# A change to a kernel

A Trainium2 kernel in raw Bass. Each change is traced through the code before it is run; then its result is given, and at the end why.

## The inputs

From the reference program:

~~~python
kernel_name = 'mk_gnn_ffn_d1_gnn_r64_75e456'
~~~

The reference program's inputs, by name, type and shape:

~~~text
x: float32 [10000, 1024]
src: int32 [5000]
dst: int32 [5000]
L0_gnn_rms_w: float32 [1024]
L0_gnn_W_down: float32 [1024, 256]
L0_gnn_Wl: float32 [256, 256]
L0_gnn_Wr: float32 [256, 256]
L0_gnn_att: float32 [4, 64]
L0_gnn_W_up: float32 [256, 1024]
L0_ffn_expert_tokens: float32 [8, 1024]
L0_ffn_W1: float32 [8, 1024, 64]
L0_ffn_b1: float32 [8, 64]
L0_ffn_W2: float32 [8, 64, 64]
L0_ffn_b2: float32 [8, 64]
L0_ffn_W3: float32 [8, 64, 1024]
L0_ffn_b3: float32 [8, 1024]
~~~

## The kernel

This version passes the check below. Parts that the changes do not touch are left out, as marked.

~~~python
from contextlib import ExitStack
import concourse.bass as bass
from concourse import mybir
N, D = 10000, 1024
E = 5000
HID, H = 256, 4
HD = HID // H
NE, EH = 8, 64
P, J = 125, 4
G = P * J
NG = N // G
KD = D // 128
KH = HID // 128
MF = NE * EH // 128
HALF = 512
NC = E // P
# ... lines 17 to 19 left out
CB = 4
NB = NC // CB
SPLIT = 112
LN_EPS, RMS_EPS = 1e-5, 1e-6
SLOPE = 0.2
TABLE = N + E // 2
CPG = NC // NG
MAPW = 100
HV = HID + H
FAR = -1.0e38
PAIRS = NE * NE
CAP = 10240
TT = 256
# ... lines 33 to 39 stand in the diff
SENT = 520
F32, F32R, BF16, I32 = mybir.dt.float32, mybir.dt.float32r, mybir.dt.bfloat16, mybir.dt.int32
ALU = mybir.AluOpType
ACT = mybir.ActivationFunctionType
AX = mybir.AxisListType
def wait(engine, sem, value):
    if isinstance(value, int) and value <= 0:
        return
    engine.wait_ge(sem, value)
def build(nc, x, src, dst, rms_w, w_down, wl, wr, att, w_up, tok, w1, b1, w2, b2, w3, b3, out):
    ctx = ExitStack()
    with ctx:
        origin = (nc.sbuf_base + 31) // 32 * 32
        def put(name, shape, dt, at):
            return nc.alloc_sbuf_tensor_at(name, shape, dt, offset=origin + at)
        def run_of(at, *items):
            made = []
            for name, shape, dt in items:
                made.append(put(name, shape, dt, at))
                size = 2 if dt == BF16 else 4
                for n in shape[1:]:
                    size *= n
                at += (size + 31) // 32 * 32
            return (*made, at)
        def sem(name):
            return ctx.enter_context(nc.semaphore(name))
        psum = ctx.enter_context(nc.psum_tensor("psum", [128, 8 * HALF], F32))
        bank = [psum[:, HALF * i:HALF * (i + 1)] for i in range(8)]
        table = nc.dram_tensor("node_table", [TABLE, 2 * HID], F32)
        where_from = nc.dram_tensor("where_from", [N, 1], I32)
        rows_x1 = nc.dram_tensor("rows_x1", [N, ROW], F32)
# ... lines 71 to 106 left out
        (ident, b3_hl, sel_t, b1p, b2p, b_raw, tile_tab, at1) = run_of(
            at0,
            ("ident", [128, 128], F32), ("b3_hl", [128, D], F32R), ("sel_t", [128, NE, NE], F32),
            ("b1p", [128, NE, NE], F32), ("b2p", [128, NE, NE], F32), ("b_raw", [128, 2, NE], F32),
            ("tile_tab", [1, 4, NT], I32))
# ... lines 112 to 117 left out
        xt_hi, xt_lo, _ = run_of(at1, ("xt_hi", [128, KD, TT], F32R), ("xt_lo", [128, KD, TT], F32R))
        w2_tab, at3 = run_of(at2, ("w2_tab", [128, SLOTS, 2 * EH], F32R))
        w2_raw = put("w2_raw", [128, SLOTS, 2 * EH], F32, at2)
        (ax, axn, axt_hi, axt_lo, ht_hi, ht_lo, trow, wd_hi, wd_lo, wlr_hi, wlr_lo, a_end) = run_of(
            at2,
            ("ax", [P, 2, J * D], F32), ("axn", [P, 2, J, D], F32),
# ... lines 124 to 128 left out
        wd_raw = put("wd_raw", [128, KD, HID], F32, a_end - 2 * KH * 2 * HID * 4 - KD * HID * 4)
        wlr_raw = put("wlr_raw", [128, KH, 2 * HID], F32, a_end - KH * 2 * HID * 4)
        (idx_rows, idx_f, tok_rows, b3_raw, b3_hi, b3_lo, own_rows, sc_t, sentinel, before_raw, ones_raw,
         rest_raw, bcap_i, p_i, setup_end) = run_of(
            at1,
            ("idx_rows", [2 * NC, 3, P + 1], I32), ("idx_f", [2 * NC, 3, P + 1], F32), ("tok_rows", [NE, D], F32),
            ("b3_raw", [2 * NE, D], F32), ("b3_hi", [2 * NE, D], F32R), ("b3_lo", [2 * NE, D], F32),
            ("own_rows", [MAPW, N // MAPW], I32), ("sc_t", [128, G], F32), ("sentinel", [128, SENT], I32),
            ("before_raw", [P, P], F32), ("ones_raw", [128, 128], F32), ("rest_raw", [P, P], F32),
            ("bcap_i", [P, PAIRS], I32), ("p_i", [P, 1], I32))
        assert setup_end <= at2
        xls, xld, dst_row, at4 = run_of(
            at2, ("xls", [P + 1, NC, HV], F32), ("xld", [P, NC, HID], F32), ("dst_row", [P + 1, E], I32))
        td, msg, at5 = run_of(
            at4, ("td", [P, TD, CG, 2 * HID], F32), ("msg", [P, 2, 2, CG, HID], F32))
        zmat, _ = run_of(at5, ("zmat", [P, NC, NC], F32))
        wup_t, b_end = run_of(at5, ("wup_t", [128, KD, HID], F32))
# ... lines 146 to 154 stand in the diff
            ("cx1", [P, J, ROW], F32), ("cx2", [P, J, ROW], F32), ("agg", [P, 2, J, HID], F32),
            ("aggt_hi", [128, 2, KH, G], F32R), ("aggt_lo", [128, 2, KH, G], F32R))
        at_cx0 = (nc.sbuf_usable_end - origin - J * ROW * 4) // 32 * 32
        cx = [put("cx0", [P, J, ROW], F32, at_cx0), cx1, cx2]
        xb, xn0, w3_raw, st_w1, st_w2, st_w3, r_end = run_of(
# ... lines 160 to 168 stand in the diff
            sem("raw_idx"), sem("raw_small"), sem("raw_wa"), sem("raw_wlr"), sem("raw_wc"))
        raw_dst_row, raw_w2 = sem("raw_dst_row"), sem("raw_w2")
# ... lines 171 to 183 left out
        b_zsel, b_v, b_l, b_lsb = sem("b_zsel"), sem("b_v"), sem("b_l"), sem("b_lsb")
        b_sb, b_num, b_den, b_self, b_out = sem("b_sb"), sem("b_num"), sem("b_den"), sem("b_self"), sem("b_out")
        wd_split, wlr_split, b_flags = sem("wd_split"), sem("wlr_split"), sem("b_flags")
        b_sum, b_slope = sem("b_sum"), sem("b_slope")
        b_mask, carry_put, w1_split_v = sem("b_mask"), sem("carry_put"), sem("w1_split_v")
        map_copied, map_put, map_loaded = sem("map_copied"), sem("map_put"), sem("map_loaded")
        rows_stored = [sem("rows_stored0"), sem("rows_stored1")]
# ... lines 191 to 198 left out
        cleared = sem("cleared")
        c_atp, c_ahi, c_alo, c_scm, c_up, c_upv = (
            sem("c_atp"), sem("c_ahi"), sem("c_alo"), sem("c_scm"), sem("c_up"), sem("c_upv"))
        c_bn, c_aggr, c_var, c_rstd, c_nb = sem("c_bn"), sem("c_aggr"), sem("c_var"), sem("c_rstd"), sem("c_nb")
        c_score, c_route, c_oh = sem("c_score"), sem("c_route"), sem("c_oh")
        c_rk1, c_prod, c_rk2, c_slot = sem("c_rk1"), sem("c_prod"), sem("c_rk2"), sem("c_slot")
        w2_hi, w2_lo = sem("w2_hi"), sem("w2_lo")
# ... lines 206 to 212 stand in the diff
            sem("r_xn"), sem("r_tp"), sem("r_hi"), sem("r_lo"), sem("r_h1"), sem("r_g1"), sem("r_h1hi"),
            sem("r_h1lo"))
# ... lines 215 to 220 left out
        t_g = table[0:N, :].rearrange("(g p j) d -> g p (j d)", p=P, j=J)
        t_half = table[:, :].rearrange("n (a d) -> (n a) d", a=2)
        t_edge = t_half[2 * N:2 * N + E, :].rearrange("(p c) d -> p c d", p=P)
        T_A, S_A, H_A, X_A = bank[0:3], bank[3], bank[4:6], bank[6:8]
        BANK_A = [0, 1, 2, 0, 1, 2, 0, 1]
        BACK_A = [1, 1, 4, 2, 2, 2, 2, 2]
        UP, T_C, SC, RK = bank[0:4], bank[4:6], bank[6], bank[7]
# ... lines 228 to 233 stand in the diff
        def messages(par):
            return psum[0:P, 2 * CG * HID * par:2 * CG * HID * (par + 1)].rearrange(
                "p (k c d) -> p k c d", k=2, c=CG)
        WP0, WPIECES = 4, 2 * KH + KD
        def weight_piece(n):
            if n < 2 * KH:
                k, cols = n // 2, slice(HALF * (n % 2), HALF * (n % 2 + 1))
# ... lines 241 to 251 left out
        def pairs(engine, body, peeled=1):
            for g in range(2 * peeled):
                body(g, g % 2)
            with engine.Fori(peeled, NG // 2 - 1) as i:
# ... lines 256 to 259 left out
        def has(g, more):
            return not isinstance(g, int) or 0 <= g + more < NG
        @block.sync
        def _(sp):
            def load_x(g, par):
                wait(sp, a_xn, J * (g - 1))
                sp.dma_start(ax[0:SPLIT, par, :], x_g[g, 0:SPLIT, :]).then_inc(ax_loaded[par], 16)
                sp.dma_start(ax[SPLIT:P, par, :], x_g[g, SPLIT:P, :]).then_inc(ax_loaded[par], 16)
# ... lines 268 to 305 left out
            sp.dma_start(from_idx[:, :, :],
                         where_from[0:N, :].rearrange("(g p j) a -> p g (j a)", p=P, j=J)).then_inc(map_loaded, 16)
# ... lines 308 to 318 left out
            def load_cx(g):
                for rows in (slice(0, SPLIT), slice(SPLIT, P)):
                    sp.dma_start(cx[g % 3][rows, :, 0:D],
                                 x_g[g, rows, :].rearrange("p (j d) -> p j d", j=J)).then_inc(cx_loaded[g % 3], 16)
            sp.wait_ge(b_lsb, 2)
            sp.dma_start(xls[P:P + 1, :, :], carry[:, :]).then_inc(carry_put, 16)
# ... lines 325 to 344 stand in the diff
                                 ).then_inc(x1_put[b], 16)
            for g in range(NG):
# ... lines 347 to 354 left out
            def load_list(t):
                off = sp.value_load(tile_tab[0:1, 0, t:t + 1], min_val=0, max_val=(PAIRS + 1) * CAP - TT)
                if t >= NI:
                    sp.wait_ge(rows_out[(t - NI) % NR], 32 * ((t - NI) // NR + 1))
                wait(sp, idx_loaded[t % 2], 16 * (t // 2))
                sp.dma_start(idx_in[:, t % NI, :],
                             lists[bass.ds(off, TT), :].rearrange("(p s) a -> p (s a)", s=NS)
                             ).then_inc(idx_loaded[t % 2], 16)
            def upper_w2(t):
# ... lines 364 to 366 left out
                sp.dma_start(w2_part(t, 1).bitcast(F32),
                             w2_tab[EH:2 * EH, bass.ds(slot, 1), :].rearrange("p a (v k) -> p (a v) k", v=2).bitcast(F32)
                             ).then_inc(w2_up, 16)
            def load_w3(t):
                for a in range(2):
                    slot = sp.value_load(tile_tab[0:1, 1 + a, t:t + 1], min_val=0, max_val=SLOTS - 1)
                    if a == 0:
                        wait(sp, r_w3lo, t - N3 + 1)
                        wait(sp, w3_in, 32 * t)
                    sp.dma_start(w3_raw[EH * a:EH * (a + 1), t % N3, :],
                                 w3[bass.ds(slot + a, 1), :, :].rearrange("e h n -> (e h) n")).then_inc(w3_in, 16)
            sp.wait_ge(r_tab, 1)
# ... lines 379 to 382 left out
            for b in range(3):
                sp.wait_ge(x1_put[b], 32 * ((NG - b + 2) // 3))
# ... lines 385 to 391 stand in the diff
            load_list(AHEAD + 1)
            for t in range(NT):
                if t + 1 < NT:
                    upper_w2(t + 1)
                if t + N3 < NT:
                    load_w3(t + N3)
                if t + AHEAD + 2 < NT:
                    load_list(t + AHEAD + 2)
            for b in range(NR):
                sp.wait_ge(rows_out[b], 32 * ((NT - b + NR - 1) // NR))
        @block.gpsimd
        def _(pool):
            pool.memset(idx_rows[:, :, :], -1)
            pool.memset(tok_st[:, :, :].bitcast(F32), 0.0)
            pool.memset(ident[:, :], 0.0).then_inc(consts, 1)
            pool.wait_ge(consts, 1)
            pool.affine_select(out=ident[:, :], in_=ident[:, :], compare_op=ALU.not_equal, fill=1.0, base=0,
# ... lines 409 to 411 left out
            pool.iota(own_rows[:, :], [[2, N // MAPW]], base=0, channel_multiplier=2 * N // MAPW)
            pool.iota(row_of_edge[:, :], [[1, NC]], base=2 * N, channel_multiplier=NC)
            pool.iota(scat_idx[:, 0:1], [[0, 1]], base=N, channel_multiplier=1)
            pool.memset(sentinel[:, :], 1 << 24).then_inc(setup_p, 1)
            pool.wait_ge(setup_p, 2)
            pool.dma_start(where_from[0:N, :].rearrange("(p i) a -> p (i a)", p=MAPW), own_rows[:, :]
# ... lines 418 to 448 left out
            def body(g, par):
# ... lines 450 to 457 left out
                pool.tensor_copy(row_now[:, :], row_of_edge[:, bass.ds(CPG * g, CPG)]).then_inc(map_copied, 1)
# ... lines 459 to 474 left out
            for b in range(NBG):
# ... lines 476 to 479 left out
                for q in range(CG):
                    c = CG * b + q
                    pool.indirect_dma_start(
                        out=xls[0:P, c, 0:HID], out_offset=None, in_=t_half[0:2 * N, :],
                        in_offset=bass.IndirectOffsetOnAxis(ap=src_idx[:, c:c + 1], axis=0)
                    ).then_inc(gathered[t], 16)
                    pool.indirect_dma_start(
                        out=td[:, t, q, :], out_offset=None, in_=table[0:N, :],
                        in_offset=bass.IndirectOffsetOnAxis(ap=dst_idx[:, c:c + 1], axis=0)
# ... lines 489 to 491 left out
            def gather_rows(g):
                wait(pool, c_atp, KH * (g - 1))
                for j in range(J):
                    pool.indirect_dma_start(
                        out=agg[:, g % 2, j, :], out_offset=None, in_=t_half,
                        in_offset=bass.IndirectOffsetOnAxis(ap=from_idx[:, g, j:j + 1], axis=0)
                    ).then_inc(agg_loaded[g % 2], 16)
            def rstd_c(g):
                pool.wait_ge(c_var, g + 1)
                pool.tensor_tensor(cx[g % 3][:, :, D], var[:, g % 2, :], neg_half[:, :], ALU.pow
                                   ).then_inc(c_rstd, 1)
            def enlist(g):
# ... lines 504 to 506 left out
                for j in range(J):
                    pool.indirect_dma_start(
                        out=lists[:, :], out_offset=bass.IndirectOffsetOnAxis(ap=slot[:, g % 2, j:j + 1], axis=0),
                        in_=tok_id[:, g, j:j + 1], in_offset=None).then_inc(list_put[g % 2], 16)
            def lower_w2_table():
                pool.wait_ge(w2_hi, 1)
                pool.tensor_tensor(w2_tab[:, :, EH:2 * EH], w2_raw[:, :, EH:2 * EH], w2_tab[:, :, 0:EH].bitcast(F32),
# ... lines 514 to 520 stand in the diff
                if g >= 1:
                    rstd_c(g - 1)
                if g + 2 < NG:
                    gather_rows(g + 2)
                if g >= 1:
                    enlist(g - 1)
                if g == S0 + 1:
                    lower_w2_table()
# ... lines 529 to 550 stand in the diff
                pool.wait_ge(r_w3hi, t + 1)
                pool.tensor_tensor(st_w3[:, t % N3, 1, :], w3_raw[:, t % N3, :], st_w3[:, t % N3, 0, :].bitcast(F32),
                                   ALU.subtract).then_inc(r_w3lo, 1)
            def put_rows(t):
                b = t % NR
                pool.wait_ge(r_res, 4 * (t + 1))
                if t + NX < NT:
                    clear_rows(t + NX)
                wait(pool, rows_out[b], 32 * (t // NR))
                for s in range(NS):
# ... lines 561 to 572 stand in the diff
            for t in range(2, AHEAD):
                take_rows(t)
            for t in range(NT):
# ... lines 576 to 583 left out
        def _(act):
            def norm(g, par, j):
                act.wait_ge(a_nb, g + 1)
                wait(act, a_tp, KD * (g - 1))
                act.activation(axn[:, par, j, :], ax[:, par, D * j:D * (j + 1)], ACT.Identity,
                               bias=nbias[:, par, j:j + 1], scale=rstd[:, par, j:j + 1]).then_inc(a_xn, 1)
            def high(g, k):
# ... lines 591 to 593 left out
                act.activation(axt_hi[:, k % 4, :], T_A[BANK_A[k]][:, 0:G], ACT.Copy).then_inc(a_hi, 1)
            def body(g, par):
                norms = {5: (0,), 6: (1,), 7: (2, 3)} if isinstance(g, int) and g == 0 else {j + 2: (j,) for j in range(J)}
# ... lines 597 to 603 left out
                for m in range(KH):
                    act.wait_ge(a_mm, KD * (g + 1))
                    wait(act, a_lr, J * (g - 1))
                    act.activation(ht_hi[:, par, m, :], H_A[m][:, 0:G], ACT.Copy).then_inc(a_hhi, 1)
                act.wait_ge(a_sc, g + 1)
                wait(act, a_sct, g)
                act.activation(sc_t[:, :], S_A[:, 0:G], ACT.Copy).then_inc(a_scp, 1)
# ... lines 611 to 617 left out
            def empty_lr(g, par, j):
                act.wait_ge(a_lr, J * g + j + 1)
                wait(act, t_stored[par], 16 * (g - par))
                act.activation(trow[:, par, 2 * HID * j:2 * HID * (j + 1)], X_A[0][0:P, :],
                               ACT.Copy).then_inc(a_ev_s, 1)
            def store_table(g, par):
                act.wait_ge(a_ev_s, 2 * (g + 1))
                act.wait_ge(a_ev_v, 2 * (g + 1))
                act.dma_start(t_g[g, 0:SPLIT, :], trow[0:SPLIT, par, :]).then_inc(t_stored[par], 16)
                act.dma_start(t_g[g, SPLIT:P, :], trow[SPLIT:P, par, :]).then_inc(t_stored[par], 16)
# ... lines 628 to 630 left out
            act.activation(tok_st[:, :, 0:NE], tok_t, ACT.Copy).then_inc(tok_split, 1)
# ... lines 632 to 636 left out
            act.activation(wlr_hi[:, :, :], wlr_raw[:, :, :], ACT.Copy).then_inc(wlr_split, 1)
            pairs(act, body, 2)
            store_table(NG - 2, 0)
            for half in range(2):
# ... lines 641 to 644 left out
                for rows in (slice(0, SPLIT), slice(SPLIT, P)):
                    act.dma_start(t_g[NG - 1, rows, columns], trow[rows, 1, columns]).then_inc(t_stored[1], 16)
            def split_piece(b):
                if b == WP0:
                    act.wait_ge(raw_wc, 16 * (1 + KD))
                hi, _, raw = weight_piece(b - WP0)
                act.activation(hi, raw, ACT.Copy).then_inc(b_split_s, 1)
            def body_b(b, t):
# ... lines 653 to 660 left out
                act.activation(xld[:, bass.ds(CG * b, CG), :], td[:, t, :, 0:HID], ACT.Copy).then_inc(b_xld, 1)
                act.wait_ge(b_sum, b + 1)
                wait(act, b_red, 2 * (b - 1))
                act.activation(msg[:, t % 2, :, :, :], messages(t % 2), ACT.Copy, scale=SLOPE).then_inc(b_slope, 1)
# ... lines 665 to 668 left out
            with act.Fori(0, NB) as b:
                for q in range(CB):
                    for h in range(H):
                        piece = xld[:, bass.ds(CB * b + q, 1), HD * h:HD * (h + 1)].rearrange("p c d -> p (c d)")
                        last = act.activation(piece, piece, ACT.Copy,
                                              scale=pexp[:, 1, h, bass.ds(CB * b + q, 1)])
                last.then_inc(b_self, 1)
            def split_agg(g):
                for m in range(KH):
                    act.wait_ge(c_atp, KH * g + m + 1)
                    wait(act, c_up, 8 * (g - 1))
                    act.activation(aggt_hi[:, g % 2, m, :], T_C[m][:, 0:G], ACT.Copy).then_inc(c_ahi, 1)
            split_agg(0)
            for g in range(NG):
                if g + 1 < NG:
                    split_agg(g + 1)
                if g == S0:
# ... lines 686 to 692 stand in the diff
                    act.activation(xn[s][:, :], xb[:, b, s, 0:D], ACT.Identity, bias=xb[:, b, s, D + 1:D + 2],
                                   scale=xb[:, b, s, D:D + 1]).then_inc(r_xn, 1)
            def high_r(t, q):
                act.wait_ge(r_tp, 4 * t + q + 1)
                wait(act, r_h1, 4 * (t - 1) + q + 1)
                act.activation(xt_hi[:, 2 * q:2 * q + 2, :].rearrange("p k n -> p (k n)"), T_R[q % 2], ACT.Copy
                               ).then_inc(r_hi, 1)
            def gelu_1(t, pair):
                act.wait_ge(r_h1, 4 * (t + 1))
                wait(act, r_h1lo, t)
                act.activation(gl1[:, :], H1[:, 0:TT], ACT.Gelu, bias=b1_of(pair)).then_inc(r_g1, 1)
                act.wait_ge(r_g1, t + 1)
                wait(act, r_h2, t)
                act.activation(h1_hi[:, :], gl1[:, :], ACT.Copy).then_inc(r_h1hi, 1)
            def gelu_2(t, pair):
                act.wait_ge(r_h2, t + 1)
                wait(act, r_h2lo, t)
                act.activation(gl2[:, :], H2[:, 0:TT], ACT.Gelu, bias=b2_of(pair)).then_inc(r_g2, 1)
                act.wait_ge(r_g2, t + 1)
                wait(act, r_y, 4 * (t - 1))
                act.activation(h2_hi[:, t % 2, :], gl2[:, :], ACT.Copy).then_inc(r_h2hi, 1)
            def b1_of(pair):
                return b1p[:, :, :].rearrange("p i j -> p (i j)")[:, bass.ds(pair, 1)]
            def b2_of(pair):
                return b2p[:, :, :].rearrange("p i j -> p (i j)")[:, bass.ds(pair, 1)]
            def choose(t, pair):
                wait(act, r_y, 4 * (t - 1))
                act.activation(sel_st[:, t % 2, :],
                               sel_t[:, :, :].rearrange("p i j -> p (i j)")[:, bass.ds(pair, 1)].broadcast_to([128, 128]),
                               ACT.Copy).then_inc(r_sel, 1)
            def pair_of(t):
                return act.value_load(tile_tab[0:1, 3, t:t + 1], min_val=0, max_val=PAIRS - 1)
            def upper_w3(t):
# ... lines 726 to 734 stand in the diff
            high_r(0, 1)
            for t in range(NT):
# ... lines 737 to 750 left out
        def _(dve):
            def bn(g, par, piece, src_tile, done):
                j, n = piece // 2, piece % 2
                dve.bn_stats(stat[:, j, 6 * n:6 * n + 6],
                             src_tile[:, HALF * n:HALF * (n + 1)]).then_inc(done, 1)
            def moments(g, par, bn_sem, aggr_sem, var_sem, scale, shift):
# ... lines 757 to 771 left out
            def bn_a(g, par, piece):
                if isinstance(g, int) and g == 0:
                    if piece % 2 == 0:
                        dve.wait_ge(first_loaded[piece // 2], 32)
# ... lines 776 to 780 left out
            dve.tensor_tensor(summing[:, :], ident[:, 0:NE], ident[:, NE:2 * NE], ALU.add).then_inc(consts_v, 1)
# ... lines 782 to 865 left out
            def score_part(g):
                dve.wait_ge(a_sct, g + 1)
                dve.wait_ge(a_sig, g + 1)
                dve.tensor_tensor(s0[:, bass.ds(g, 1), :, :].rearrange("p a j e -> p (a j) e"),
                                  S_A[0:P, 0:J * NE].rearrange("p (j e) -> p j e", j=J),
                                  sig[:, bass.ds(g, 1), :].rearrange("p a j -> p (a j)").unsqueeze(2)
                                  .broadcast_to([P, J, NE]), ALU.mult).then_inc(a_s0, 1)
# ... lines 873 to 935 left out
            def sum_scores(b, t):
                if 0 <= b - WP0 < WPIECES:
                    split_low(b)
                if b == WP0 - 1:
                    dve.wait_ge(tok_tp, 2)
                    dve.scalar_tensor_tensor(tok_c[:, :, :], bank[4][:, 0:NE].unsqueeze(1).broadcast_to([128, KD, NE]),
                                             -1.0 / D, tok_c[:, :, :], ALU.mult, ALU.add).then_inc(tok_centred, 1)
# ... lines 943 to 949 left out
                rows = msg[:, par, :, :, :].rearrange("p k c d -> p (k c) d")
# ... lines 951 to 963 left out
            for q in range(2):
                dve.wait_ge(b_max_t, q + 1)
                dve.tensor_copy(max_t[:, q, :], bank[q][0:2 * NC, 0:P]).then_inc(b_max, 1)
# ... lines 967 to 1005 left out
            for kind in range(2):
                dve.wait_ge(b_back, 2)
                dve.tensor_tensor(pe_pair[:, kind, :, :], pe_pair[:, kind, :, :],
                                  bank[2][0:P, 0:H * NC].rearrange("p (h c) -> p h c", h=H),
                                  ALU.subtract).then_inc(b_max, 1)
            dve.wait_ge(b_exp, 1)
            dve.tensor_copy(xls[0:P, :, HID:HV], pexp[:, 0, :, :].rearrange("p h c -> p c h"))
            def weigh(b):
                rows = xls[0:P, bass.ds(CB * b, CB), 0:HID].rearrange("p c (h d) -> p c h d", h=H)
                dve.tensor_tensor(rows, rows,
                                  pexp[:, 0, :, bass.ds(CB * b, CB)].rearrange("p h c -> p c h").unsqueeze(3)
# ... lines 1017 to 1030 stand in the diff
            dve.tensor_copy(carry[:, :], bank[4][0:NC, 0:HV]).then_inc(b_lsb, 1)
            def finish(b, par):
                sums = psum[0:P, 4 * HALF * par:4 * HALF * (par + 1)].rearrange("p (q n) -> p q n", q=CB)
                own = pexp[:, 1, :, bass.ds(CB * b, CB)].rearrange("p h c -> p c h")
                rows = xld[:, bass.ds(CB * b, CB), :]
                by_head = rows.rearrange("p q (h d) -> p q h d", h=H)
                dve.wait_ge(b_num, b + 1)
                dve.scalar_tensor_tensor(tot[:, :, :], sums[:, :, HID:HV], 1e-16, own, ALU.add, ALU.add
                                         ).then_inc(b_den, 1)
                dve.wait_ge(b_self, b + 1)
# ... lines 1041 to 1053 stand in the diff
                for par in range(2):
                    finish(2 * i + par, par)
# ... lines 1056 to 1065 stand in the diff
                dve.wait_ge(c_ahi, KH * g + m + 1)
                dve.tensor_tensor(aggt_lo[:, g % 2, m, :], T_C[m][:, 0:G], aggt_hi[:, g % 2, m, :].bitcast(F32),
                                  ALU.subtract).then_inc(c_alo, 1)
            def residual(g, u):
# ... lines 1070 to 1072 left out
                dve.wait_ge(c_up, 8 * g + u + 1)
                piece = cx[g % 3][:, j, HALF * n:HALF * (n + 1)]
                dve.tensor_tensor(piece, piece, UP[u % 4][0:P, :], ALU.add).then_inc(c_upv, 1)
# ... lines 1076 to 1080 left out
            def bias_c(g):
                dve.wait_ge(c_rstd, g + 1)
                dve.scalar_tensor_tensor(cx[g % 3][:, :, D + 1], mv[:, g % 2, :, 0], -1.0, cx[g % 3][:, :, D],
                                         ALU.mult, ALU.mult).then_inc(c_nb, 1)
            own = score[:, :, :].unsqueeze(3).broadcast_to([P, J, NE, NE])
            other = score[:, :, :].unsqueeze(2).broadcast_to([P, J, NE, NE])
# ... lines 1087 to 1095 left out
            def break_ties(g):
                dve.wait_ge(c_route, 7 * g + 2)
                dve.tensor_tensor(ties[:, :, :, :], ties[:, :, :, :],
                                  tie[:, :, :].unsqueeze(1).broadcast_to([P, J, NE, NE]), ALU.mult).then_inc(c_route, 1)
# ... lines 1100 to 1108 left out
            def both(g):
                dve.wait_ge(c_route, 7 * g + 6)
                dve.tensor_tensor(ties[:, :, :, :], sel[:, :, :].unsqueeze(3).broadcast_to([P, J, NE, NE]),
                                  sel[:, :, :].unsqueeze(2).broadcast_to([P, J, NE, NE]), ALU.mult).then_inc(c_route, 1)
# ... lines 1113 to 1131 left out
            for g in range(NG):
                more = g + 1 < NG
# ... lines 1134 to 1210 left out
            dve.tensor_copy(tile_tab[:, :, :], SC[0:1, 0:4 * 128].rearrange("a (q t) -> a q t", q=4)[:, :, 0:NT]
                            ).then_inc(r_tab, 1)
# ... lines 1213 to 1224 left out
                dve.tensor_tensor(h2_lo[:, t % 2, :], gl2[:, :], h2_hi[:, t % 2, :].bitcast(F32), ALU.subtract
                                  ).then_inc(r_h2lo, 1)
# ... lines 1227 to 1233 stand in the diff
            def second_of(t):
                return dve.value_load(tile_tab[0:1, 2, t:t + 1], min_val=0, max_val=SLOTS - 1)
            def stage_w1(t, a, e):
                wait(dve, r_h1, 4 * (t - 1))
                dve.tensor_copy(
                    st_w1[:, t % 2, :, :, EH * a:EH * (a + 1)].rearrange("p v k h -> p (v k) h"),
                    w1_tab[:, bass.ds(e + a, 1), :, :, :].rearrange("p e v k h -> p (e v k) h")).then_inc(r_w1, 1)
            def lower_w2(t, e):
                wait(dve, r_h2, t - 1)
                dve.tensor_copy(w2_part(t, 0),
                                w2_tab[0:EH, bass.ds(e, 1), :].rearrange("p a (v k) -> p (a v) k", v=2)
                                ).then_inc(r_w2, 1)
# ... lines 1246 to 1258 stand in the diff
            for t in range(NT):
                more = t + 1 < NT
                low_r(t, 2)
                low_r(t, 3)
                if more:
# ... lines 1264 to 1270 left out
                if more:
# ... lines 1272 to 1281 left out
        def _(pe):
# ... lines 1283 to 1314 left out
            def left_right(g, par, j):
# ... lines 1316 to 1321 left out
                for m in range(KH):
                    rows = slice(P * j, P * (j + 1))
# ... lines 1324 to 1406 left out
            for q in range(2):
                pe.transpose(bank[q][0:2 * NC, 0:P], pexp[:, 0, 2 * q:2 * q + 2, :].rearrange("p h c -> p (h c)"),
                             ident[0:P, 0:P]).then_inc(b_max_t, 1)
            pe.wait_ge(b_flags, 3)
            pe.wait_ge(b_tip, 1)
            for n, columns in enumerate((tips[:, :, :].rearrange("p a q -> p (a q)"), chunk_flags[:, 0, :],
                                         chunk_flags[:, 1, :])):
                last = pe.transpose(bank[2][0:H, 2 * NC * n:2 * NC * (n + 1)], columns, ident[0:2 * NC, 0:2 * NC])
            last.then_inc(b_max_t, 1)
            pe.wait_ge(b_tip, 3)
            pe.transpose(bank[3][0:2 * NC, 0:H], carried[:, 0, 0:2 * NC], ident[0:H, 0:H])
            pe.transpose(bank[3][0:2 * NC, H:2 * H], carried[:, 1, 1:2 * NC + 1], ident[0:H, 0:H]
                         ).then_inc(b_max_t, 1)
            pe.wait_ge(b_carried, 6)
            for q in range(2):
                pe.transpose(bank[2][0:P, 2 * NC * q:2 * NC * (q + 1)], max_t[:, q, :],
                             ident[0:2 * NC, 0:2 * NC]).then_inc(b_back, 1)
            pe.wait_ge(b_mask, 3)
            for c in range(NC):
                pe.wait_ge(b_v, c // CB + 1)
                last = pe.matmul(bank[3][0:NC, 0:HV], zmat[:, c, :], xls[0:P, c, :], start=c == 0,
# ... lines 1428 to 1430 left out
            pe.matmul(bank[4][0:NC, 0:HV], earlier[:, :], lsb[:, :], start=True, stop=True,
                      skip_group_check=True).then_inc(b_l, 1)
            def segment_sums(b, par):
# ... lines 1434 to 1449 stand in the diff
                    wait(pe, c_alo, KH * (g - 1) + m + 1)
                    for j in range(J):
                        last = pe.transpose(T_C[m][:, P * j:P * (j + 1)], agg[:, g % 2, j, 128 * m:128 * (m + 1)],
                                            ident[0:P, 0:P])
                    last.then_inc(c_atp, 1)
            def scores(g):
                pe.wait_ge(c_alo, KH * (g + 1))
                wait(pe, c_score, g)
                for j in range(J):
                    rows = slice(P * j, P * (j + 1))
                    for m in range(KH):
                        last = product(SC[0:P, NE * j:NE * (j + 1)],
                                       (aggt_hi[:, g % 2, m, rows], aggt_lo[:, g % 2, m, rows]),
                                       (m2_hi[:, m, :], m2_lo[:, m, :]), m == 0, m == KH - 1)
                last.then_inc(c_scm, 1)
            def up(g, u):
                wait(pe, c_upv, 8 * g + u - 3)
                j, n = u // 2, u % 2
                for m in range(KH):
                    rows, cols = slice(P * j, P * (j + 1)), slice(HALF * n, HALF * (n + 1))
                    last = product(UP[u % 4][0:P, :], (aggt_hi[:, g % 2, m, rows], aggt_lo[:, g % 2, m, rows]),
                                   (wup_hi[:, m, cols], wup_lo[:, m, cols]), m == 0, m == KH - 1)
                last.then_inc(c_up, 1)
# ... lines 1473 to 1517 left out
            def turn_r(t, q):
                wait(pe, r_lo, 4 * t + q - 1)
                if q == 0:
                    pe.wait_ge(r_xn, NS * (t + 1))
# ... lines 1522 to 1542 left out
            def down(t, u):
# ... lines 1544 to 1550 left out
                rows = slice(128 * s, 128 * (s + 1))
# ... lines 1552 to 1593 left out
~~~

## The check

Each version is built for the chip and then run in the instruction-level simulator with its race detector on. The run must end, and the outputs must be finite and agree with the reference within bounds. A version can fail by a data race, a semaphore race, a deadlock, NaN or inf, wrong values, a read of memory that it has not written, or a refusal by the build. The simulator fills memory that was never written with NaN and refuses most reads of bytes that still belong to an earlier tile.

## Change 1, to the kernel above

~~~diff
--- before.py
+++ after.py
@@ -33,7 +33,7 @@
 NS = TT // 128
 NT = (N + NE * (NE - 1) // 2 * (TT - 1)) // TT
 NX, NI, AHEAD = 8, 16, 5
-NOLD, NR, N3 = 4, 4, 3
+NR, N3 = 4, 3
 ROW = D + 8
 SLOTS = NE - 1
 LAST_PAIR = (NE - 2) * NE + NE - 1
@@ -146,9 +146,9 @@
         max_t, seg, tips, tip_row, carried, carried_t, _ = run_of(
             at4, ("max_t", [2 * NC, 2, P], F32), ("seg", [2 * NC, 2, 2, P], F32), ("tips", [2 * NC, 2, 2], F32),
             ("tip_row", [H, 3, 2 * NC], F32), ("carried", [H, 2, 2 * NC + 1], F32), ("carried_t", [2 * NC, 2, H], F32))
-        (smat, tot, rden, lsb, carry, _) = run_of(
+        (smat, tot, rden, lsb, carry, sums_end) = run_of(
             at4,
-            ("smat", [P + 1, 2, CB, P], F32), ("tot", [P, CB, H], F32),
+            ("smat", [P + 1, NC - 2 * CB, P], F32), ("tot", [P, CB, H], F32),
             ("rden", [P, CB, H], F32), ("lsb", [NC, HV], F32), ("carry", [NC, HV], F32))
         (cx1, cx2, agg, aggt_hi, aggt_lo, c_end) = run_of(
             at3,
@@ -160,9 +160,9 @@
             at3,
             ("xb", [128, NX, NS, ROW], F32), ("xn0", [128, D], F32), ("w3_raw", [128, N3, D], F32),
             ("st_w1", [128, 2, 2, KD, 128], F32R), ("st_w2", [128, 2, 2, 128], F32R), ("st_w3", [128, N3, 2, D], F32R))
-        tail = put("tail", [128, NOLD * NS * ROW], F32, at3)
         xn = [xn0, xn1]
         assert c_end <= at_cx0 and edges_end + NI * NS * 4 <= at0 and xn_end <= at0, (c_end, at_cx0, edges_end, xn_end, at0)
+        assert sums_end <= at_cx0
         assert origin + max(a_end, b_end, r_end) <= nc.sbuf_usable_end, (a_end, b_end, r_end, nc.sbuf_usable_end - origin)
         consts = sem("consts")
         raw_idx, raw_small, raw_wa, raw_wlr, raw_wc = (
@@ -206,7 +206,7 @@
         turns = sem("turns")
         r_col, r_row, r_tab = sem("r_col"), sem("r_row"), sem("r_tab")
         idx_loaded = [sem(f"idx_loaded{b}") for b in range(2)]
-        r_clear = sem("r_clear")
+        r_clear, far_zero = sem("r_clear"), sem("far_zero")
         rows_in = [sem(f"rows_in{b}") for b in range(NR)]
         rows_out = [sem(f"rows_out{b}") for b in range(NR)]
         r_xn, r_tp, r_hi, r_lo, r_h1, r_g1, r_h1hi, r_h1lo = (
@@ -228,6 +228,8 @@
         T_R, H1, H2, Y = bank[0:2], bank[2], bank[3], bank[4:8]
         ranks = RK[0:P, 0:J * PAIRS].rearrange("p (j b) -> p j b", j=J)
         x1_g = rows_x1[:, :].rearrange("(g p j) d -> g p (j d)", p=P, j=J)
+        def rows_of(t):
+            return (t + NX // 2) % NX
         def w2_part(t, a):
             return st_w2[EH * a:EH * (a + 1), t % 2, :, EH * a:EH * (a + 1)]
         S0 = 3
@@ -325,20 +327,20 @@
             load_cx(0)
             def store_rows(b, par):
                 sp.wait_ge(b_out, b + 1)
-                sp.dma_start(t_edge[:, bass.ds(CB * b, CB), :], xld[:, bass.ds(CB * b, CB), :]
-                             ).then_inc(rows_stored[par], 16)
+                for rows in (slice(0, SPLIT), slice(SPLIT, P)):
+                    sp.dma_start(t_edge[rows, bass.ds(CB * b, CB), :], xld[rows, bass.ds(CB * b, CB), :]
+                                 ).then_inc(rows_stored[par], 16)
             with sp.Fori(0, NB // 2) as i:
                 for par in range(2):
                     store_rows(2 * i + par, par)
             for par in range(2):
-                sp.wait_ge(rows_stored[par], 16 * (NB // 2))
-            sp.wait_ge(cleared, 1)
+                sp.wait_ge(rows_stored[par], 32 * (NB // 2))
             load_cx(1)
             load_cx(2)
             def store_x1(g):
                 sp.wait_ge(c_nb, g + 1)
                 if g < 3:
-                    sp.wait_ge(cleared, 2)
+                    sp.wait_ge(cleared, 1)
                 b = g % 3
                 for rows in (slice(0, SPLIT), slice(SPLIT, P)):
                     sp.dma_start(x1_g[g, rows, :], cx[b][rows, :, :].rearrange("p j d -> p (j d)")
@@ -385,7 +387,7 @@
             load_w3(0)
             load_w3(1)
             sp.wait_ge(w2_lo, 1)
-            sp.wait_ge(cleared, 3)
+            sp.wait_ge(cleared, 2)
             upper_w2(0)
             load_w3(2)
             load_list(AHEAD)
@@ -514,7 +516,7 @@
                                    ALU.subtract).then_inc(w2_lo, 1)
             pool.wait_ge(map_loaded, 16)
             for par in range(2):
-                pool.wait_ge(rows_stored[par], 16 * (NB // 2))
+                pool.wait_ge(rows_stored[par], 32 * (NB // 2))
             gather_rows(0)
             gather_rows(1)
             for g in range(NG):
@@ -529,22 +531,20 @@
             rstd_c(NG - 1)
             enlist(NG - 1)
             def clear_rows(t):
-                pool.memset(xb[:, t % NX, :, D:D + 2], 0.0).then_inc(r_clear, 1)
+                pool.memset(xb[:, rows_of(t), :, D:D + 2], 0.0).then_inc(r_clear, 1)
             def take_rows(t):
                 b = t % NR
                 if t >= NX:
                     pool.wait_ge(rows_out[(t - NX) % NR], 32 * ((t - NX) // NR + 1))
                 wait(pool, rows_in[b], 32 * (t // NR))
                 pool.wait_ge(idx_loaded[t % 2], 16 * (t // 2 + 1))
-                if t < NOLD:
-                    pool.wait_ge(r_clear, t + 1)
-                elif t < NX:
-                    pool.wait_ge(cleared, 4)
+                if t < NX:
+                    pool.wait_ge(far_zero, t + 1)
                 else:
-                    pool.wait_ge(r_clear, NOLD + t - NX + 1)
+                    pool.wait_ge(r_clear, t - NX + 1)
                 for s in range(NS):
                     pool.indirect_dma_start(
-                        out=xb[:, t % NX, s, :], out_offset=None, in_=rows_x1[:, :],
+                        out=xb[:, rows_of(t), s, :], out_offset=None, in_=rows_x1[:, :],
                         in_offset=bass.IndirectOffsetOnAxis(ap=idx_in[:, t % NI, s:s + 1], axis=0),
                         bounds_check=N - 1, oob_is_err=False).then_inc(rows_in[b], 16)
             def lower_w3(t):
@@ -561,12 +561,10 @@
                     pool.indirect_dma_start(
                         out=out[:, :],
                         out_offset=bass.IndirectOffsetOnAxis(ap=idx_in[:, t % NI, s:s + 1], axis=0),
-                        in_=xb[:, t % NX, s, 0:D], in_offset=None, bounds_check=N - 1, oob_is_err=False
+                        in_=xb[:, rows_of(t), s, 0:D], in_offset=None, bounds_check=N - 1, oob_is_err=False
                     ).then_inc(rows_out[b], 16)
             for b in range(3):
                 pool.wait_ge(x1_put[b], 32 * ((NG - b + 2) // 3))
-            for t in range(NOLD):
-                clear_rows(t)
             take_rows(0)
             take_rows(1)
             lower_w3(0)
@@ -686,7 +684,7 @@
                     act.wait_ge(raw_w2, 16 * 2)
                     act.activation(w2_tab[:, :, 0:EH], w2_raw[:, :, EH:2 * EH], ACT.Copy).then_inc(w2_hi, 1)
             def norm_r(t):
-                b = t % NX
+                b = rows_of(t)
                 act.wait_ge(rows_in[t % NR], 32 * (t // NR + 1))
                 wait(act, r_tp, 4 * t)
                 for s in range(NS):
@@ -726,9 +724,18 @@
                 act.wait_ge(w3_in, 32 * (t + 1))
                 wait(act, r_y, 4 * (t - N3 + 1))
                 act.activation(st_w3[:, t % N3, 0, :], w3_raw[:, t % N3, :], ACT.Copy).then_inc(r_w3hi, 1)
-            act.wait_ge(r_tab, 1)
+            def zero_rows(t):
+                act.activation(xb[:, rows_of(t), :, :].rearrange("p s d -> p (s d)"),
+                               ident[:, 0:1].broadcast_to([128, NS * ROW]), ACT.Copy, scale=0.0).then_inc(far_zero, 1)
+            act.activation(b_raw[:, 0, 0:1], ident[:, 0:1], ACT.Gelu)
+            act.wait_ge(c_up, 8 * NG)
+            for t in range(NX // 2):
+                zero_rows(t)
             for b in range(3):
                 act.wait_ge(x1_put[b], 32 * ((NG - b + 2) // 3))
+            for t in range(NX // 2, NX):
+                zero_rows(t)
+            act.wait_ge(r_tab, 1)
             upper_w3(0)
             norm_r(0)
             high_r(0, 0)
@@ -1017,14 +1024,13 @@
                                   .broadcast_to([P, CB, H, HD]), ALU.mult).then_inc(b_v, 1)
             with dve.Fori(0, NB) as b:
                 weigh(b)
-            def same_segment(b, par):
-                wait(dve, b_num, b - 1)
-                dve.tensor_tensor(smat[:, par, :, :],
+            def same_segment(b, at):
+                dve.tensor_tensor(smat[:, bass.ds(CB * at, CB), :],
                                   dst_row[:, bass.ds(CB * P * b, CB * P)].rearrange("p (c e) -> p c e", c=CB),
                                   dst_col[:, bass.ds(CB * b, CB)].unsqueeze(2).broadcast_to([P + 1, CB, P]),
                                   ALU.is_equal).then_inc(b_sb, 1)
-            same_segment(0, 0)
-            same_segment(1, 1)
+            with dve.Fori(0, NB - 2) as b:
+                same_segment(b, b)
             dve.wait_ge(b_l, 1)
             dve.tensor_copy(lsb[:, :], bank[3][0:NC, 0:HV]).then_inc(b_lsb, 1)
             dve.wait_ge(b_l, 2)
@@ -1041,13 +1047,12 @@
                 dve.tensor_tensor(rows, sums[:, :, 0:HID], rows, ALU.add).then_inc(b_den, 1)
                 dve.wait_ge(b_den, 3 * b + 1)
                 dve.reciprocal(rden[:, :, :], tot[:, :, :]).then_inc(b_den, 1)
-                if has_batch(b, 2):
-                    same_segment(b + 2, par)
+                if isinstance(b, int) and b == 1:
+                    same_segment(NB - 2, 0)
+                    same_segment(NB - 1, 1)
                 dve.wait_ge(b_den, 3 * b + 3)
                 dve.tensor_tensor(by_head, by_head, rden[:, :, :].unsqueeze(3).broadcast_to([P, CB, H, HD]),
                                   ALU.mult).then_inc(b_out, 1)
-            def has_batch(b, more):
-                return not isinstance(b, int) or b + more < NB
             for par in range(2):
                 finish(par, par)
             with dve.Fori(1, NB // 2 - 1) as i:
@@ -1056,10 +1061,8 @@
             for par in range(2):
                 finish(NB - 2 + par, par)
             for par in range(2):
-                dve.wait_ge(rows_stored[par], 16 * (NB // 2))
-            dve.memset(tail[96:128, :], 0.0).then_inc(cleared, 1)
+                dve.wait_ge(rows_stored[par], 32 * (NB // 2))
             dve.memset(cx[0][:, :, D + 2:ROW], 0.0)
-            dve.wait_ge(cleared, 1)
             dve.memset(cx[1][:, :, D + 2:ROW], 0.0)
             dve.memset(cx[2][:, :, D + 2:ROW], 0.0).then_inc(cleared, 1)
             def low_agg(g, m):
@@ -1227,7 +1230,7 @@
             def result(t, u):
                 s, n = u // 2, u % 2
                 dve.wait_ge(r_y, 4 * t + u + 1)
-                piece = xb[:, t % NX, s, HALF * n:HALF * (n + 1)]
+                piece = xb[:, rows_of(t), s, HALF * n:HALF * (n + 1)]
                 dve.scalar_tensor_tensor(piece, Y[u], 0.5, piece, ALU.mult, ALU.add).then_inc(r_res, 1)
             def first_of(t):
                 return dve.value_load(tile_tab[0:1, 1, t:t + 1], min_val=0, max_val=SLOTS - 1)
@@ -1246,13 +1249,12 @@
             for b in range(3):
                 dve.wait_ge(x1_put[b], 32 * ((NG - b + 2) // 3))
             dve.memset(st_w2[:, :, :, :].bitcast(F32), 0.0).then_inc(cleared, 1)
-            dve.memset(xb[:, NOLD:NX, :, :], 0.0).then_inc(cleared, 1)
             dve.wait_ge(r_tab, 1)
             e = first_of(0)
             stage_w1(0, 0, e)
             stage_w1(0, 1, second_of(0))
             dve.wait_ge(w2_lo, 1)
-            dve.wait_ge(cleared, 3)
+            dve.wait_ge(cleared, 2)
             lower_w2(0, e)
             low_r(0, 0)
             low_r(0, 1)
@@ -1434,16 +1436,13 @@
                 pe.wait_ge(b_sb, b + 1)
                 wait(pe, b_out, b - 1)
                 for q in range(CB):
-                    last = pe.matmul(bank[4 * par + q][0:P, 0:HV], smat[:, par, q, :],
-                                     xls[:, bass.ds(CB * b + q, 1), :].rearrange("p c d -> p (c d)"),
+                    last = pe.matmul(bank[4 * par + q][0:P, 0:HV], smat[:, CB * (b % (NB - 2)) + q, :],
+                                     xls[:, CB * b + q, :],
                                      start=True, stop=True, skip_group_check=True)
                 last.then_inc(b_num, 1)
             pe.wait_ge(carry_put, 16)
-            segment_sums(0, 0)
-            segment_sums(1, 1)
-            with pe.Fori(1, NB // 2) as i:
-                for par in range(2):
-                    segment_sums(2 * i + par, par)
+            for b in range(NB):
+                segment_sums(b, b % 2)
             def turn_agg(g):
                 pe.wait_ge(agg_loaded[g % 2], 16 * J * (g // 2 + 1))
                 for m in range(KH):
~~~

### Trace

1. Hunks in order.
 - Constants: NOLD goes.
 - Layout: `smat` grows from [126, 2, 4, 125] to [126, 32, 125]. `sums_end` is kept and asserted against `at_cx0`, and `tail` goes.
 - Semaphores and helpers: `far_zero` is new, and `rows_of(t) = (t+4)%8` is new.
 - SP: edge stores are split at partition 112, so `rows_stored` totals become 32*(NB//2). The `cleared` thresholds drop by one.
 - Pool: `rows_stored` total, `rows_of` slots, and `far_zero` for t < 8. The four initial `clear_rows` go.
 - ACT: a Gelu into `b_raw`, then `zero_rows` for eight xb slots, with `r_tab` waited for later.
 - DVE: `same_segment` runs for eight batches up front and the last two in `finish(1)`. The tail and xb memsets go, and `result` uses `rows_of`.
 - PE: `segment_sums` is unrolled, with smat slot `CB*(b%8)+q`.

2. Numbers: NC=40, CB=4, NB=10, NG=20, NX=8, NS=2, ROW=1032, NT=17140//256=66. N3, NR and NI are unchanged.

3. Does the larger smat fit?
 - smat takes 32*125*4 = 16000 bytes, tot and rden 64 each, lsb and carry 1040 rounded to 1056 each. The sum is 18240.
 - at4 = at2 + 41600 (xls) + 40960 (xld) + 20000 (dst_row) = at2+102560, so sums_end = at2+120800.
 - at_cx0 is the usable end minus 16512, rounded down.
 - The phase A run: ax and axn 32768 each, trow 16384, wd hi/lo 16384, wlr hi/lo 8192. ht hi/lo are [2,2,500], 16000 together. axt hi/lo, indexed `k % 4` with 500 columns, are 16000 together. The total is 138496.
 - Some of those shapes are left out and are inferred from their indexing. Since a_end must fit, at_cx0 is at least at2+121984, above 120800 by 1184 bytes. The new assert holds on that reading.

4. What does smat now overwrite?
 - It covers max_t, seg, tips, tip_row, carried and carried_t (4736 bytes), then part of td.
 - PE reads max_t and carried before `b_back`, which DVE waits for before the `pe_pair` subtraction.
 - td was read in the message pass. ACT's `b_exp`, waited for by DVE, is later in ACT's FIFO than the xld copies.
 - Could smat reach zmat at at5? `messages(par)` beside bank 4 used for tok suggests CG=2. Then at5 = at4+4096*TD+8192, and even TD=2 gives 16384, above smat's 16000. lsb and carry are written only after `b_l`, which follows the zmat products. Closed.

5. same_segment against PE.
 - The Fori runs b=0..7, writing chunks 4b..4b+3, and b_sb reaches 8.
 - `finish(1)` is called with a Python int in `finish(par, par)`, so the branch is taken once. It emits batch 8 into chunks 0..3 and batch 9 into 4..7, and b_sb reaches 10. In the Fori, b is symbolic; at the end it is 8 and 9.
 - PE batch 8 reads `CB*(8%8)` = 0..3, and batch 9 reads 4..7. Middle batch 5 reads 20..23, written by trip 5.
 - Does the overwrite race batches 0 and 1? `finish(1)` began with `dve.wait_ge(b_num, 2)`, so both are complete.
 - Does PE starve? Batches 2..7 need b_sb≤8, already posted, and b_out≥b-1 from earlier finishes. Batch 8 needs b_sb 9, and `finish(1)` needs only b_num 2, b_self 2 and its own b_den. No cycle.

6. Same-engine hazards in finish: reciprocal waits `3b+1` for tot, and the multiply waits `3b+3` for rden. The Trainium skill's Vector engine page says a following Vector instruction is not by itself a safe reader, and these waits supply the order without the removed same_segment between them.

7. PE operands: smat [126,125] and `xls[:, CB*b+q, :]` [126,260] match, and 260 fp32 fit one bank. Banks 4*par+q are reused after `b_out` reaches b-1, which is finish(b-2). Closed.

8. Edge stores: each batch posts 16+16 on its parity, five batches give 160 = 32*5. SP, Pool and DVE all wait for 160, the full total, so no partial count of several DMAs is used. The row slices 0:112 and 112:125 are disjoint and start at dim 0.

9. `cleared`: the cx memsets post 1 and the st_w2 memset posts 2. Waits are `store_x1` 1, SP 2, DVE 2. The former wait for 4 is gone. Without the tail memset, what protects `load_cx(1)`? cx1 lies over xls. The stores require b_out 10, hence b_num 10, so PE has finished xls. The cx memsets touch D+2:ROW only, disjoint from the loads. Closed.

10. Which bytes do the xb slots cover?
 - One slot is 8256 bytes. Slots 0..3 span at3..at3+33024, exactly cx1 and cx2 (16512 each).
 - Slots 4..7 span 33024..66048. agg (8192) and aggt hi/lo (8000 each) end at 57216.
 - cx0 is out of reach: r_end lies 59392 bytes past xb's end and must fit, while cx0 is the last 16512 bytes.
 - `zero_rows(0..3)` hits slots 4..7 and `zero_rows(4..7)` hits 0..3.

11. Is the early zeroing ordered?
 - ACT waits `c_up` 160. PE matmuls complete in order, so all up products and the earlier transposes of agg are done. The gathers were waited for through agg_loaded, and low_agg through c_alo.
 - `scores(19)` also reads aggt. Its place in the PE loop is left out. `split_agg(g)` reuses the parity after `c_up` 8*(g-1), which fits scores before up but does not prove it. This is residual risk.
 - xld stores are ordered through Pool's rows_stored wait, the gathers, then PE.

12. The late zeroing waits for all x1_put, 32*7, 32*7, 32*6, which is 20 stores. That covers the DMA reads of cx1 and cx2 and the writes before `c_nb`. Closed.

13. zero_rows operand: ident column 0 is finite, step 0 over 2064, Copy with scale 0.0 gives zeros. The output is one contiguous run in SBUF. All 128 partitions are written, 125..127 included, which replaces tail. ident's writer is ordered through PE's transposes.

14. Gelu into `b_raw[:, 0, 0:1]`: does a later reader want b_raw? gelu_1 and gelu_2 read b1p and b2p. The lines building those are left out. If they run before the low_agg calls of group 18, c_alo to PE to c_atp orders them before this ACT instruction. The inputs are 0 and 1. ACT's later Copy is present in every table set, as the Trainium skill's ScalarE page says.

15. Gathers: take_rows(t<8) waits far_zero t+1, take_rows(0) needs slot 4 zeroed, and take_rows(7) needs slot 3, the eighth increment. Rows skipped by the bounds check then read as zeros, scale and bias included. For t=8, put_rows(0) posts r_clear 1 and take_rows(8) waits 8-8+1=1. t=65 waits 58, and put_rows(57) posts the 58th. rows_of(t+8)=rows_of(t).

16. Slot consistency: take, norm_r, result, put and clear all use rows_of, and no printed xb access keeps `t % NX`.

17. Deadlock over ACT's new order: c_up needs PE, DVE (c_upv), Pool (agg_loaded) and SP (cx_loaded), with ACT's split_agg all issued. x1_put needs SP, DVE and Pool, none waiting on far_zero before it. ACT formerly waited for r_tab at this point, so r_tab needs nothing later from ACT. Closed.

18. Weighing: no printed line yields a fault. The riskiest new access is the write of slots 4..7 over agg and aggt, closed by `act.wait_ge(c_up, 8 * NG)` provided scores precede the last up. Next are the 1184-byte smat margin and the b_raw scratch. The forecast is a pass.

Verdict before the run: it passes the check (chance of passing: 83 in 100).

### Result

The version passed the check. It also gave the right result on a Trainium2 chip.

## Why change 1 passed

A near version failed with a data race:

~~~text
RaceCondition: Single-core race (core 0)
WRITE(cx0_178) without proper synchronization with prior op READ(carry_172) that updates carry_put to 16, but this WRITE only waited on carry_put >= 0. Both are SDMA packets (numbered per (queue, engine) ring, over the whole run, in the order their producers registered them): prior is packets on HWDGE queue of SP (qSPDynamicHW) engines 0,1,2,3,4,5,6,7,8,9 (#88 on engine 0); current is packets on HWDGE queue of SP (qSPDynamicHW) engines 0,1,2,3,4,5,6,7,8,9,10,11,12,13,14,15 (#89 on engine 0): the two DMAs spray these bytes over their engines differently (or the simulator does not know which eng [cut]
[cut]
~~~

From that version to this one (the hunks that bear on the fault; 13 others are left out):

~~~diff
--- before.py
+++ after.py
@@ -149,5 +149,5 @@
         (smat, tot, rden, lsb, carry, sums_end) = run_of(
             at4,
-            ("smat", [P + 1, NC - CB, P], F32), ("tot", [P, CB, H], F32),
+            ("smat", [P + 1, NC - 2 * CB, P], F32), ("tot", [P, CB, H], F32),
             ("rden", [P, CB, H], F32), ("lsb", [NC, HV], F32), ("carry", [NC, HV], F32))
         (cx1, cx2, agg, aggt_hi, aggt_lo, c_end) = run_of(
@@ -161,8 +161,7 @@
             ("xb", [128, NX, NS, ROW], F32), ("xn0", [128, D], F32), ("w3_raw", [128, N3, D], F32),
             ("st_w1", [128, 2, 2, KD, 128], F32R), ("st_w2", [128, 2, 2, 128], F32R), ("st_w3", [128, N3, 2, D], F32R))
-        tail = put("tail", [128, NOLD * NS * ROW], F32, at3)
         xn = [xn0, xn1]
         assert c_end <= at_cx0 and edges_end + NI * NS * 4 <= at0 and xn_end <= at0, (c_end, at_cx0, edges_end, xn_end, at0)
-        assert sums_end <= at5
+        assert sums_end <= at_cx0
         assert origin + max(a_end, b_end, r_end) <= nc.sbuf_usable_end, (a_end, b_end, r_end, nc.sbuf_usable_end - origin)
         consts = sem("consts")
@@ -1029,5 +1030,5 @@
                                   dst_col[:, bass.ds(CB * b, CB)].unsqueeze(2).broadcast_to([P + 1, CB, P]),
                                   ALU.is_equal).then_inc(b_sb, 1)
-            with dve.Fori(0, NB - 1) as b:
+            with dve.Fori(0, NB - 2) as b:
                 same_segment(b, b)
             dve.wait_ge(b_l, 1)
@@ -1048,5 +1049,6 @@
                 dve.reciprocal(rden[:, :, :], tot[:, :, :]).then_inc(b_den, 1)
                 if isinstance(b, int) and b == 1:
-                    same_segment(NB - 1, 0)
+                    same_segment(NB - 2, 0)
+                    same_segment(NB - 1, 1)
                 dve.wait_ge(b_den, 3 * b + 3)
                 dve.tensor_tensor(by_head, by_head, rden[:, :, :].unsqueeze(3).broadcast_to([P, CB, H, HD]),
@@ -1437,5 +1437,5 @@
                 wait(pe, b_out, b - 1)
                 for q in range(CB):
-                    last = pe.matmul(bank[4 * par + q][0:P, 0:HV], smat[:, CB * (b % (NB - 1)) + q, :],
+                    last = pe.matmul(bank[4 * par + q][0:P, 0:HV], smat[:, CB * (b % (NB - 2)) + q, :],
                                      xls[:, CB * b + q, :],
                                      start=True, stop=True, skip_group_check=True)
~~~

The easiest place to break is the top of the `smat` run, where `carry` sits. SP issues `sp.dma_start(xls[P:P + 1, :, :], carry[:, :])` and then `load_cx(0)` with no `carry_put` wait between them, so `carry` and `cx0` must not share bytes unless the read and the later write of each shared byte go through the same ring, that is, one queue of one DMA engine. The Trainium skill's DMA page says that nothing orders DMAs across the 16 engines, even from one queue, and the message reports that these two spread their bytes over the engines differently.

In the near version `smat` had `NC - CB` = 36 chunks: 18000 bytes, padded to 18016. That put `carry` at at2+121760 to at2+122800. Its only bound was `sums_end <= at5`, which says nothing about `at_cx0`. The message names exactly WRITE(cx0) against READ(carry), so `at_cx0` lies below at2+122800.

Here `NC - 2 * CB` = 32 chunks take 16000 bytes and the run ends at at2+120800. `assert sums_end <= at_cx0` holds, since the build accepted it. The two batches without chunks of their own reuse chunks 0 to 7. They are written in `finish(1)` after `dve.wait_ge(b_num, b + 1)`, so PE has finished reading batches 0 and 1. In the kernel before the change `smat` took only 4000 bytes, which kept `carry` far below `cx0`.

The trace in hindsight. The forecast was right. Step 3 decided it: 18240 bytes from at4, end at2+120800, and an inferred floor of at2+121984 for `at_cx0`, 1184 bytes apart. The trace never named the pair that the margin guards, `carry` read by SP's DMA against `load_cx(0)`, and ranked the zeroing over agg as the greater risk. Step 3 inferred left-out shapes; step 4 guessed CG and TD; step 11 on `scores` and step 14 on `b_raw` readers rested on left-out lines. The pass settles the assert and shows no checker fault in the orders doubted in steps 11 and 14. The near version's `sums_end <= at5` also puts at5 at least 20256 bytes above at4, so lsb and carry stay clear of zmat.

To carry over. When a buffer grows in a hand-placed SBUF run, recompute where the last buffers of the run end against every tensor placed from the other end, and look for back-to-back DMAs on one queue that would touch both. An assert against a different boundary does not cover that overlap.
